# A change to a kernel

A Trainium2 kernel in Tile for eight cores. Each change is traced through the code before it is run; then its result is given, and at the end why.

## The inputs

From the reference program:

~~~python
kernel_name = 'mk_adj_resnorm_d1_adj_r2_368dfd'
_drawn_inputs = setup_float32
def setup_float32(seed: int=0):
    np.random.seed(seed)
    _w = jnp.asarray
    def _rec_inputs():
        import jax
        import jax.numpy as jnp
        _gk = jax.random.key(0)
        x = -0.0005963 + 1.001 * jax.random.normal(jax.random.fold_in(_gk, 1), (2048, 256), jnp.float32)
        _a = jax.random.bernoulli(jax.random.fold_in(_gk, 2), 0.0078125, (2048, 2048))
        _a = jnp.logical_or(_a, jnp.swapaxes(_a, -1, -2))
        _a = jnp.logical_or(_a, jnp.eye(2048, dtype=bool))
        _af = _a.astype(jnp.float32)
        adj = _af
        return (x, adj)
    x, adj = _rec_inputs()
    def _L0_gnn_setup():
        import jax, jax.numpy as jnp
        import numpy as np
        N = 3072
        D_IN = 256
        D_OUT = 256
        DENSITY = 0.005
        key = jax.random.key(0)
        ks = jax.random.split(key, 12)
        x = jax.random.normal(ks[0], (N, D_IN), dtype=jnp.float32)
        adj_a = (jax.random.uniform(ks[1], (N, N)) < DENSITY).astype(jnp.float32)
        adj_b = (jax.random.uniform(ks[2], (N, N)) < DENSITY).astype(jnp.float32)
        W_sa = jax.random.normal(ks[3], (D_IN, D_OUT), dtype=jnp.float32) * (1.414 / np.sqrt(D_IN + D_OUT))
        a_sa = jax.random.normal(ks[4], (1, 2 * D_OUT), dtype=jnp.float32) * (1.414 / np.sqrt(1 + 2 * D_OUT))
        stdv = 1.0 / np.sqrt(D_OUT)
        W_gcnb = jax.random.uniform(ks[5], (D_IN, D_OUT), minval=-stdv, maxval=stdv, dtype=jnp.float32)
        b_gcnb = jax.random.uniform(ks[6], (D_OUT,), minval=-stdv, maxval=stdv, dtype=jnp.float32)
        s = 1.0 / np.sqrt(2 * D_IN)
        Wa = jax.random.uniform(ks[7], (1, 2 * D_IN), minval=-s, maxval=s, dtype=jnp.float32)
        ba = jax.random.uniform(ks[8], (1,), minval=-s, maxval=s, dtype=jnp.float32)
        Wb = jax.random.uniform(ks[9], (1, 2 * D_IN), minval=-s, maxval=s, dtype=jnp.float32)
        bb = jax.random.uniform(ks[10], (1,), minval=-s, maxval=s, dtype=jnp.float32)
        return {'x': x, 'adj_a': adj_a, 'adj_b': adj_b, 'W_sa': W_sa, 'a_sa': a_sa, 'W_gcnb': W_gcnb, 'b_gcnb': b_gcnb, 'Wa': Wa, 'ba': ba, 'Wb': Wb, 'bb': bb}
    _L0_gnn_all = _L0_gnn_setup()
    _L0_gnn_in = {k: v for k, v in _L0_gnn_all.items() if k in ('W_sa', 'a_sa', 'W_gcnb', 'b_gcnb', 'Wa', 'ba', 'Wb', 'bb')}
    del _L0_gnn_all
    return {'x': x, 'adj': adj, 'L0_gnn_W_sa': _L0_gnn_in['W_sa'], 'L0_gnn_a_sa': _L0_gnn_in['a_sa'], 'L0_gnn_W_gcnb': _L0_gnn_in['W_gcnb'], 'L0_gnn_b_gcnb': _L0_gnn_in['b_gcnb'], 'L0_gnn_Wa': _L0_gnn_in['Wa'], 'L0_gnn_ba': _L0_gnn_in['ba'], 'L0_gnn_Wb': _L0_gnn_in['Wb'], 'L0_gnn_bb': _L0_gnn_in['bb']}
def setup_float32(seed=0):
    import zlib
    import numpy as np
    out = dict(_drawn_inputs(seed))
    spreads = {}
    factors = {'L0_gnn_a_sa': 5.401, 'L0_gnn_b_gcnb': 8.0, 'L0_gnn_Wa': 4.394}
    for name, (base, spread) in spreads.items():
        noise = np.random.default_rng([zlib.crc32(name.encode()), seed]).standard_normal(out[name].shape)
        drawn = base * np.exp(spread * noise) if base else spread * noise
        out[name] = jnp.asarray(drawn.astype(out[name].dtype))
    for name, factor in factors.items():
        out[name] = (out[name] * factor).astype(out[name].dtype)
    return out
def setup_inputs():
    return {k: jnp.asarray(v).astype(jnp.bfloat16) for k, v in setup_float32(0).items()}
~~~

## The kernel

This version passes the check below.

~~~python
import math
import concourse.bass as bass
import concourse.tile as tile
from concourse import mybir
from concourse.libnrt import ArmIdentity
from concourse.masks import make_identity
from concourse.replica_groups import get_dma_mask_from_physical, logical_to_physical_core_id
BF = mybir.dt.bfloat16
F32 = mybir.dt.float32
ACT = mybir.ActivationFunctionType
ALU = mybir.AluOpType
AX = mybir.AxisListType
P = 128
N = 2048
D = 256
R = 256
NT = N // P
NODE = 128
NWARM = 10
def input_shard_spec():
    return {"adj": (("core_a", "core_b", "hbm"), None)}
def kernel(tc, ins, outs):
    nc = tc.nc
    x, adj = ins["x"], ins["adj"]
    W_sa, a_sa = ins["L0_gnn_W_sa"], ins["L0_gnn_a_sa"]
    W_g, b_g = ins["L0_gnn_W_gcnb"], ins["L0_gnn_b_gcnb"]
    Wa, ba, Wb, bb = (ins["L0_gnn_" + k] for k in ("Wa", "ba", "Wb", "bb"))
    out = outs[0]
    PE, V, S, G = nc.tensor, nc.vector, nc.scalar, nc.gpsimd
    def mm(o, l, r, start=False, stop=False):
        PE.matmul(o, lhsT=l, rhs=r, start=start, stop=stop, skip_group_check=True)
    with (
        tc.sbuf_pool(name="sb", bufs=1) as sb,
        tc.psum_pool(name="ps", bufs=1) as ps,
        tc.manual_schedule(),
    ):
        wsa = sb.tile([P, 2, D], BF, name="wsa")
        acol = sb.tile([P, 4], BF, name="acol")
        arow = sb.tile([1, 2 * D], BF, name="arow")
        xown = sb.tile([P, 2, D], BF, name="xown")
        x_sb = sb.tile([P, NT, D], BF, name="x_sb")
        adj_sb = sb.tile([P, 2, N], BF, name="adj_sb")
        wgx = sb.tile([P, 2, D + 2], BF, name="wgx")
        brow = sb.tile([P, D + 2], BF, name="brow")
        wc = sb.tile([P, 2, 4], BF, name="wc")
        wcol = sb.tile([P, 2, 4], BF, name="wcol")
        slp = sb.tile([P, 2, 2], BF, name="slp")
        ident = sb.tile([P, P], BF, name="ident")
        ones = sb.tile([P, R], BF, name="ones")
        mhalf = sb.tile([P, 2], F32, name="mhalf")
        lneps = sb.tile([P, 1], F32, name="lneps")
        every = [sb.tile([P, 7, D], BF, name=f"every{t}") for t in range(2)]
        mine = [sb.tile([P, D], BF, name=f"mine{t}") for t in range(2)]
        st = sb.tile([P, 2, 9], F32, name="st")
        junk = sb.tile([P, 1], F32, name="junk")
        sro = sb.tile([P, 2], F32, name="sro")
        srg = sb.tile([P, 8, 2], F32, name="srg")
        dhg = [sb.tile([P, 8, D + 2], BF, name=f"dhg{t}") for t in range(2)]
        def load_x(eng, lo, hi):
            eng.dma_start(out=x_sb[:, lo:hi, :], in_=x[P * lo : P * hi, :].rearrange("(t p) d -> p t d", p=P))
        def load_adj(eng, q):
            eng.dma_start(
                out=adj_sb[:, :, 512 * q : 512 * q + 512],
                in_=adj[:, 512 * q : 512 * q + 512].rearrange("(t p) j -> p t j", t=2),
            )
        nc.sync.dma_start(out=wsa[:], in_=W_sa.rearrange("(c p) d -> p c d", p=P))
        load_adj(nc.sync, 0)
        nc.sync.dma_start(out=arow[:], in_=a_sa[:, :])
        pid = S.partition_id()
        S.dma_start(out=xown[:], in_=x[bass.ds(pid * R, R), :].rearrange("(t p) d -> p t d", t=2))
        load_x(nc.sync, 0, 4)
        load_adj(nc.sync, 1)
        load_adj(nc.sync, 2)
        load_x(nc.sync, 4, 8)
        load_x(nc.sync, 8, 12)
        V.memset(ones[:], 1.0)
        V.memset(brow[:], 0.0)
        make_identity(nc, ident[:])
        G.memset(mhalf[:], -0.5)
        G.memset(lneps[:], math.log(1e-5))
        S.activation(junk[:], lneps[:], ACT.Exp)
        for t in range(2):
            V.memset(every[t][:], 0.0)
        V.memset(st[:, :, 6:8], 0.0)
        V.memset(st[:, :, 8:9], 4e-5 * D)
        pm = ps.tile([P, 512], F32, name="pm")
        psl = ps.tile([P, 512], F32, name="psl")
        pT = ps.tile([P, 2, R], F32, name="pT")
        pz = [ps.tile([P, 512], F32, name=f"pz{t}") for t in range(2)]
        def tr_tile(dt, name):
            return ps.tile([P, 1024 if dt == BF else 512], dt, name=name, tag="tr", bufs=3)
        adjT = sb.tile([P, NT, R], BF, name="adjT")
        e1 = sb.tile([P, NT, R], BF, name="e1")
        dm = sb.tile([P, NT, R], BF, name="dm")
        e2 = sb.tile([P, NT, R], BF, name="e2")
        down = sb.tile([P, 2], F32, name="down")
        dho = [sb.tile([P, D + 2], BF, name=f"dho{t}") for t in range(2)]
        xTo = sb.tile([P, 2, R], BF, name="xTo")
        eps = sb.tile([P, 2], F32, name="eps")
        wsaT = sb.tile([P, 2, D], BF, name="wsaT")
        Tb = sb.tile([P, 2, R], BF, name="Tb")
        gate = sb.tile([P, 2, 2], F32, name="gate")
        v1 = sb.tile([P, 2, D], F32, name="v1")
        rs = sb.tile([P, 2], F32, name="rs")
        iga = sb.tile([P, 2], F32, name="iga")
        x2 = sb.tile([P, 2, D], BF, name="x2")
        mv = sb.tile([P, 2, 2], F32, name="mv")
        rstd = sb.tile([P, 2], F32, name="rstd")
        z = [sb.tile([P, D], F32, name=f"z{t}") for t in range(2)]
        th = [sb.tile([P, D], BF, name=f"th{t}") for t in range(2)]
        y = [sb.tile([P, D], BF, name=f"y{t}") for t in range(2)]
        pas = {}
        def warm(n):
            for _ in range(n):
                mm(pz[1][:, 0:R], ones[:, 0:P], ones[:], start=True, stop=True)
        def nsr(j):
            return srg[:, j // 2, j % 2 : j % 2 + 1]
        def adj_transposes(q, lo=0, hi=4, into=None):
            dst = tr_tile(BF, f"pa{q}")[:] if into is None else into
            for u in range(lo, hi):
                pas[4 * q + u] = dst
                j = 4 * q + u
                for t in range(2):
                    PE.transpose(
                        dst[:, u * R + t * P : u * R + t * P + P], adj_sb[:, t, j * P : j * P + P], ident[:]
                    )
        def adj_evac(q, copy, lo=0, hi=4):
            copy(adjT[:, 4 * q + lo : 4 * q + hi, :].rearrange("p t i -> p (t i)"), pas[4 * q + lo][:, R * lo : R * hi])
        def t_mms(q, lo=0, hi=4):
            for j in range(4 * q + lo, 4 * q + hi):
                for c in range(2):
                    mm(pT[:, c, :], x_sb[:, j, c * P : c * P + P], adjT[:, j, :],
                       start=j == 0 and c == 0, stop=j == NT - 1)
        def p_mms(t, par, qs=range(4)):
            for j in (4 * q + 2 * u + par for q in qs for u in range(2)):
                mm(pz[0][:, 0 : D + 1], e2[:, j, 0:P], dhg[par][:, j // 2, 0 : D + 1], start=j == 0, stop=j == NT - 1)
        def p_last(par, lo):
            n = D // 2 + (lo > 0)
            for j in (4 * q + 2 * u + par for q in range(4) for u in range(2)):
                mm(pl[lo > 0][:, 0:n], e2[:, j, P:R], dhg[par][:, j // 2, lo : lo + n],
                   start=j == 0, stop=j == NT - 1)
        def exps(par, qs):
            for j in (4 * q + 2 * u + par for q in qs for u in range(2)):
                S.activation(e1[:, j, :], psl[:, 0:R], ACT.Exp, bias=nsr(j))
        def masks(q):
            js = slice(4 * q, 4 * q + 4)
            V.tensor_scalar(dm[:, js, :], adjT[:, js, :], 0.0, None, op0=ALU.not_equal)
        def mins(par, q):
            w = (slice(None), slice(4 * q + par, 4 * q + 4, 2), slice(None))
            V.tensor_tensor(e2[w], e1[w], dm[w], op=ALU.min)
        def own_rows(t):
            if t == 0:
                S.activation(dho[t][:, 0:D], pz[t][:, 0:D], ACT.Copy, scale=down[:, t : t + 1])
            else:
                V.tensor_scalar(dho[t][:, 0:D], pz[t][:, 0:D], down[:, t : t + 1], None, op0=ALU.mult)
            G.tensor_copy(dho[t][:, D : D + 2], down[:, t : t + 1].to_broadcast([P, 2]))
        def spread(t):
            return cc.remote_dma_broadcast_einops(
                dhg[t][:], dho[t][:], remote_sem=cc.sems[1 + t], repeat="R p f -> S p R f"
            )
        with tc.collective(replica_groups=[list(range(8))], shared_outs=[srg[:], dhg[0][:], dhg[1][:]], sems=3) as cc:
            for o, src in enumerate((ba, bb)):
                G.dma_start(out=brow[0:1, D + o : D + o + 1], in_=src.rearrange("(o d) -> o d", o=1))
            warm(NWARM)
            ptw = tr_tile(BF, "ptw")
            for dc in range(2):
                for kc in range(2):
                    PE.transpose(
                        ptw[:, dc * D + kc * P : dc * D + kc * P + P], wsa[:, kc, dc * P : dc * P + P], ident[:]
                    )
            V.tensor_copy(wsaT[:].rearrange("p a b -> p (a b)"), ptw[:, 0:512])
            adj_transposes(0, 0, 2)
            pac = pm[:, 8:12]
            for c in range(4):
                mm(pac[:, c : c + 1], arow[:, P * c : P * c + P], ones[0:1, 0:1], start=c == 0, stop=True)
            V.tensor_copy(acol[:], pac)
            adj_evac(0, S.copy, 0, 2)
            pxo = [tr_tile(BF, "pxo"), pz[0][:].bitcast(BF)]
            for kc in range(2):
                for t in range(2):
                    PE.transpose(pxo[kc][:, t * P : t * P + P], xown[:, t, kc * P : kc * P + P], ident[:])
            pw = pm[:, 16:20].rearrange("p (k s) -> p k s", k=2)
            for kc in range(2):
                for dc in range(2):
                    mm(pw[:, kc, :], wsaT[:, dc, kc * P : kc * P + P],
                       acol[:].rearrange("p (s c) -> p c s", s=2)[:, dc, :],
                       start=kc == 0 and dc == 0, stop=dc == 1)
            V.tensor_copy(xTo[:, 0, :], pxo[0][:, 0:R])
            V.tensor_scalar(wcol[:, :, 0:2], pw, -0.99, None, op0=ALU.mult)
            V.tensor_copy(xTo[:, 1, :], pxo[1][:, 0:R])
            V.scalar_tensor_tensor(
                wcol[:, :, 2:4], in0=pw, scalar=-0.99, in1=wcol[:, :, 0:2], op0=ALU.mult, op1=ALU.subtract
            )
            V.tensor_scalar(x2[:], xown[:], 2.0, None, op0=ALU.mult)
            adj_transposes(0, 2, 4, into=tr_tile(BF, "pa0b")[:])
            adj_evac(0, S.copy, 2, 4)
            t_mms(0, 0, 1)
            psc = pm[:, 32:36].rearrange("p (t s) -> p t s", t=2)
            for t in range(2):
                for k, (kc, v) in enumerate(((0, 0), (1, 0), (0, 2), (1, 2))):
                    mm(psc[:, t, :], xTo[:, kc, t * P : t * P + P], wcol[:, kc, v : v + 2],
                       start=t == 0 and k == 0, stop=k == 3)
            V.tensor_copy(sro[:], psc[:, :, 1])
            V.memset(adj_sb[:, 0, 1536:1537], 0.0)
            t_mms(0, 1, 2)
            inc = cc.remote_dma_broadcast_einops(srg[:], sro[:], remote_sem=cc.sems[0], repeat="R p f -> S p R f")
            load_adj(nc.sync, 3)
            load_x(nc.sync, 12, 16)
            with nc.allow_non_contiguous_dma(reason="small columns"):
                for g, w in enumerate((Wa, Wb)):
                    nc.sync.dma_start(out=wc[:, g, :], in_=w.rearrange("o (c p) -> p (o c)", p=P))
            nc.sync.dma_start(out=wgx[:, :, 0:D], in_=W_g.rearrange("(c p) d -> p c d", p=P))
            nc.sync.dma_start(out=brow[0:1, 0:D], in_=b_g.rearrange("(o d) -> o d", o=1))
            V.tensor_copy(slp[:, :, 0], psc[:, :, 0])
            V.tensor_tensor(slp[:, :, 1], psc[:, :, 0], slp[:, :, 0], op=ALU.subtract)
            S.activation(down[:], psc[:, :, 1], ACT.Exp, scale=0.01 / 0.99)
            for t in range(2):
                for kc in range(2):
                    mm(pz[t][:, 0:D], xTo[:, kc, t * P : t * P + P], wsa[:, kc, :], start=kc == 0, stop=kc == 1)
            own_rows(0)
            own_rows(1)
            inc0 = spread(0)
            adj_transposes(1)
            adj_evac(1, V.tensor_copy)
            for t in range(2):
                for v in range(2):
                    mm(psl[:, t * P : t * P + P], slp[:, t, v : v + 1].to_broadcast([P, P]), ident[:],
                       start=t == 0 and v == 0, stop=v == 1)
            S.activation(eps[:], psc[:, :, 0], ACT.Exp, bias=lneps[:], scale=-0.01 / 0.99)
            cc.wait_inc(cc.sems[0], inc, acquire=[srg[:]])
            exps(0, range(4))
            adj_transposes(2)
            adj_evac(2, V.tensor_copy)
            G.tensor_copy(junk[:], e1[:, 8, 0:1])
            incs = [inc0, spread(1)]
            G.tensor_copy(wgx[:, :, D : D + 2], wc[:, :, 0:2].rearrange("p g c -> p c g"))
            for t in range(2):
                cc.wait_inc(cc.sems[1 + t], incs[t], acquire=[dhg[t][:]])
        with tc.collective(replica_groups=[list(range(8))], shared_outs=[every[0][:], every[1][:]], sems=4) as cc:
            t_mms(0, 2, 4)
            t_mms(1)
            adj_transposes(3)
            t_mms(2)
            masks(0)
            masks(1)
            mins(0, 0)
            mins(0, 1)
            adj_evac(3, V.tensor_copy)
            t_mms(3)
            masks(2)
            mins(0, 2)
            masks(3)
            mins(0, 3)
            exps(1, range(4))
            V.tensor_copy(Tb[:].rearrange("p a b -> p (a b)"), pT[:].rearrange("p a b -> p (a b)"))
            for q in range(4):
                mins(1, q)
            pl = [tr_tile(F32, "pl"), pz[1]]
            sums = [pz[0][:, D : D + 1], pz[1][:, D // 2 : D // 2 + 1]]
            pv = [tr_tile(F32, f"pv{t}") for t in range(2)]
            def value_bias(t):
                mm(pv[t][:, 0 : D + 2], ones[:, 0:P], brow[:], start=True)
                for c in range(2):
                    mm(pv[t][:, D : D + 2], xTo[:, c, t * P : t * P + P], wc[:, :, 2 + c])
            def value_mms(t):
                for c in range(2):
                    mm(pv[t][:, 0 : D + 2], Tb[:, c, t * P : t * P + P], wgx[:, c, :], stop=c == 1)
            def gates(t):
                S.activation(gate[:, t, :], pv[t][:, D : D + 2], ACT.Tanh, scale=0.5)
                G.tensor_scalar(gate[:, t, :], gate[:, t, :], 1.0, 1e-20, op0=ALU.add, op1=ALU.max)
            def value_scale(t):
                S.activation(v1[:, t, :], pv[t][:, 0:D], ACT.Copy, scale=gate[:, t, 1:2])
            p_mms(0, 0)
            value_bias(0)
            value_bias(1)
            value_mms(0)
            value_mms(1)
            p_mms(0, 1)
            for lo in (D // 2, 0):
                for par in range(2):
                    p_last(par, lo)
            def row_scale(t):
                V.scalar_tensor_tensor(
                    rs[:, t : t + 1], in0=sums[t], scalar=eps[:, t : t + 1], in1=iga[:, t : t + 1],
                    op0=ALU.add, op1=ALU.mult,
                )
            def row_inv(t):
                V.reciprocal(rs[:, t : t + 1], rs[:, t : t + 1])
            def gated(t, lo, hi, src):
                V.scalar_tensor_tensor(
                    z[t][:, lo:hi], in0=src, scalar=rs[:, t : t + 1], in1=v1[:, t, lo:hi], op0=ALU.mult, op1=ALU.add
                )
            def squash(t):
                S.activation(th[t][:], z[t][:], ACT.Tanh, scale=0.25)
            def norm_y(t):
                V.tensor_tensor(y[t][:], th[t][:], x2[:, t, :], op=ALU.add)
            def norm_aggr(t):
                V.bn_aggr(mv[:, t, :], st[:, t, :])
                if t == 0:
                    G.tensor_tensor(rstd[:, 0:1], mv[:, 0, 1:2], mhalf[:, 0:1], op=ALU.pow)
                else:
                    S.activation(rstd[:, 1:2], mv[:, 1, 1:2], ACT.Abs_reciprocal_sqrt)
            def norm_out(t):
                (V if t else G).tensor_scalar(
                    mine[t][:], y[t][:], mv[:, t, 0:1], rstd[:, t : t + 1], op0=ALU.subtract, op1=ALU.mult
                )
            def send(t):
                for arm in tc.SwitchCoreId([mybir.EngineType.Pool], n=NODE):
                    rank = arm.logical % 8
                    base = arm.logical - rank
                    if rank == 0:
                        if t == 0:
                            cc.wait_entry_barrier(synchronizes=[every[0][:], every[1][:]])
                        incs = 0
                        for r in range(1, 8):
                            m = get_dma_mask_from_physical(logical_to_physical_core_id(base + r), arm.pa.phys)
                            incs += m.bit_count()
                        cc.wait_inc(cc.sems[t], incs, acquire=[every[t][:]])
                    else:
                        dst = ArmIdentity(logical_to_physical_core_id(base), n=NODE)
                        m = get_dma_mask_from_physical(arm.pa.phys, dst.pa.phys)
                        cc.remote_dma(
                            every[t][:, rank - 1, :], mine[t][:], remote_sem=cc.sems[t], local_sem=cc.sems[2 + t],
                            pid=dst.pa.pnc, routing_id=dst.pa.rid, dma_engine_mask=m,
                        )
            def sends_done():
                for arm in tc.SwitchCoreId([mybir.EngineType.Pool], n=NODE):
                    rank = arm.logical % 8
                    if rank:
                        dst = logical_to_physical_core_id(arm.logical - rank)
                        m = get_dma_mask_from_physical(arm.pa.phys, dst)
                        for t in range(2):
                            cc.wait_inc(cc.sems[2 + t], m.bit_count(), acquire_for_writing=[mine[t][:]])
            for t in range(2):
                gates(t)
            value_scale(0)
            value_scale(1)
            V.reciprocal(iga[:], gate[:, :, 0])
            row_scale(0)
            row_inv(0)
            gated(0, 0, D, pz[0][:, 0:D])
            squash(0)
            row_scale(1)
            row_inv(1)
            norm_y(0)
            gated(1, D // 2, D, pl[1][:, 0 : D // 2])
            V.bn_stats(st[:, 0, 0:6], y[0][:])
            norm_aggr(0)
            gated(1, 0, D // 2, pl[0][:, 0 : D // 2])
            squash(1)
            norm_out(0)
            send(0)
            norm_y(1)
            V.bn_stats(st[:, 1, 0:6], y[1][:])
            norm_aggr(1)
            norm_out(1)
            send(1)
            sent = G.memset(junk[:], 0.0)
            sends_done()
        oview = out.rearrange("(r t p) d -> t p r d", t=2, p=P)
        for t in range(2):
            nc.sync.dma_start(out=oview[t, :, 0, :], in_=mine[t][:])
        stores = [nc.sync.dma_start(out=oview[t, :, 1:8, :], in_=every[t][:]) for t in range(2)]
        tc.add_manual_dep(stores[0].ins, sent.ins.name,
            mybir.DependencyInfo(mybir.DependencyClass.Sync, mybir.DependencyReason.DATA), reason="sends first")
~~~

## The check

Each version is built for the chip and then run in the instruction-level simulator with its race detector on. The run must end, and the outputs must be finite and agree with the reference within bounds. A version can fail by a data race, a semaphore race, a deadlock, NaN or inf, wrong values, a read of memory that it has not written, or a refusal by the build. The simulator fills memory that was never written with NaN and refuses most reads of bytes that still belong to an earlier tile. Tile gives a tile its slot at its first write; tiles of one tag take their slots in the order in which the code first writes them, while other ready work may be reordered; a deadlock over slots is found when the kernel is built.

## Change 1, to the kernel above

~~~diff
--- before.py
+++ after.py
@@ -53,6 +53,7 @@
         mine = [sb.tile([P, D], BF, name=f"mine{t}") for t in range(2)]
         st = sb.tile([P, 2, 9], F32, name="st")
         junk = sb.tile([P, 1], F32, name="junk")
+        junk2 = sb.tile([P, 1], F32, name="junk2")
         sro = sb.tile([P, 2], F32, name="sro")
         srg = sb.tile([P, 8, 2], F32, name="srg")
         dhg = [sb.tile([P, 8, D + 2], BF, name=f"dhg{t}") for t in range(2)]
@@ -101,8 +102,8 @@
         Tb = sb.tile([P, 2, R], BF, name="Tb")
         gate = sb.tile([P, 2, 2], F32, name="gate")
         v1 = sb.tile([P, 2, D], F32, name="v1")
+        iga = sb.tile([P, 2], F32, name="iga")
         rs = sb.tile([P, 2], F32, name="rs")
-        iga = sb.tile([P, 2], F32, name="iga")
         x2 = sb.tile([P, 2, D], BF, name="x2")
         mv = sb.tile([P, 2, 2], F32, name="mv")
         rstd = sb.tile([P, 2], F32, name="rstd")
@@ -131,13 +132,10 @@
                 for c in range(2):
                     mm(pT[:, c, :], x_sb[:, j, c * P : c * P + P], adjT[:, j, :],
                        start=j == 0 and c == 0, stop=j == NT - 1)
-        def p_mms(t, par, qs=range(4)):
+        def p_mms(t, par, lo, qs=range(4)):
+            n = D // 2 + (lo > 0)
             for j in (4 * q + 2 * u + par for q in qs for u in range(2)):
-                mm(pz[0][:, 0 : D + 1], e2[:, j, 0:P], dhg[par][:, j // 2, 0 : D + 1], start=j == 0, stop=j == NT - 1)
-        def p_last(par, lo):
-            n = D // 2 + (lo > 0)
-            for j in (4 * q + 2 * u + par for q in range(4) for u in range(2)):
-                mm(pl[lo > 0][:, 0:n], e2[:, j, P:R], dhg[par][:, j // 2, lo : lo + n],
+                mm(pzh[t][lo > 0][:, 0:n], e2[:, j, t * P : t * P + P], dhg[par][:, j // 2, lo : lo + n],
                    start=j == 0, stop=j == NT - 1)
         def exps(par, qs):
             for j in (4 * q + 2 * u + par for q in qs for u in range(2)):
@@ -145,8 +143,8 @@
         def masks(q):
             js = slice(4 * q, 4 * q + 4)
             V.tensor_scalar(dm[:, js, :], adjT[:, js, :], 0.0, None, op0=ALU.not_equal)
-        def mins(par, q):
-            w = (slice(None), slice(4 * q + par, 4 * q + 4, 2), slice(None))
+        def mins(par, q, lo=0, hi=R):
+            w = (slice(None), slice(4 * q + par, 4 * q + 4, 2), slice(lo, hi))
             V.tensor_tensor(e2[w], e1[w], dm[w], op=ALU.min)
         def own_rows(t):
             if t == 0:
@@ -253,10 +251,12 @@
             mins(0, 3)
             exps(1, range(4))
             V.tensor_copy(Tb[:].rearrange("p a b -> p (a b)"), pT[:].rearrange("p a b -> p (a b)"))
-            for q in range(4):
+            for q in range(2):
                 mins(1, q)
-            pl = [tr_tile(F32, "pl"), pz[1]]
-            sums = [pz[0][:, D : D + 1], pz[1][:, D // 2 : D // 2 + 1]]
+            for q in range(2, 4):
+                mins(1, q, 0, P)
+            pzh = [[pm, pz[0]], [tr_tile(F32, "pl"), pz[1]]]
+            sums = [pz[t][:, D // 2 : D // 2 + 1] for t in range(2)]
             pv = [tr_tile(F32, f"pv{t}") for t in range(2)]
             def value_bias(t):
                 mm(pv[t][:, 0 : D + 2], ones[:, 0:P], brow[:], start=True)
@@ -270,15 +270,22 @@
                 G.tensor_scalar(gate[:, t, :], gate[:, t, :], 1.0, 1e-20, op0=ALU.add, op1=ALU.max)
             def value_scale(t):
                 S.activation(v1[:, t, :], pv[t][:, 0:D], ACT.Copy, scale=gate[:, t, 1:2])
-            p_mms(0, 0)
-            value_bias(0)
-            value_bias(1)
-            value_mms(0)
-            value_mms(1)
-            p_mms(0, 1)
+            for q in range(4):
+                for lo in (D // 2, 0):
+                    p_mms(0, 0, lo, (q,))
+            for t in range(2):
+                value_bias(t)
+            for t in range(2):
+                value_mms(t)
+            for lo in (D // 2, 0):
+                p_mms(0, 1, lo)
             for lo in (D // 2, 0):
                 for par in range(2):
-                    p_last(par, lo)
+                    p_mms(1, par, lo)
+            def seen(t):
+                V.tensor_copy(junk2[:], v1[:, t, 0:1])
+            def gate_inv(t):
+                V.reciprocal(iga[:, t : t + 1], gate[:, t, 0:1])
             def row_scale(t):
                 V.scalar_tensor_tensor(
                     rs[:, t : t + 1], in0=sums[t], scalar=eps[:, t : t + 1], in1=iga[:, t : t + 1],
@@ -286,12 +293,13 @@
                 )
             def row_inv(t):
                 V.reciprocal(rs[:, t : t + 1], rs[:, t : t + 1])
-            def gated(t, lo, hi, src):
+            def gated(t, lo):
                 V.scalar_tensor_tensor(
-                    z[t][:, lo:hi], in0=src, scalar=rs[:, t : t + 1], in1=v1[:, t, lo:hi], op0=ALU.mult, op1=ALU.add
+                    z[t][:, lo : lo + D // 2], in0=pzh[t][lo > 0][:, 0 : D // 2], scalar=rs[:, t : t + 1],
+                    in1=v1[:, t, lo : lo + D // 2], op0=ALU.mult, op1=ALU.add,
                 )
-            def squash(t):
-                S.activation(th[t][:], z[t][:], ACT.Tanh, scale=0.25)
+            def squash(t, lo):
+                S.activation(th[t][:, lo : lo + D // 2], z[t][:, lo : lo + D // 2], ACT.Tanh, scale=0.25)
             def norm_y(t):
                 V.tensor_tensor(y[t][:], th[t][:], x2[:, t, :], op=ALU.add)
             def norm_aggr(t):
@@ -301,7 +309,7 @@
                 else:
                     S.activation(rstd[:, 1:2], mv[:, 1, 1:2], ACT.Abs_reciprocal_sqrt)
             def norm_out(t):
-                (V if t else G).tensor_scalar(
+                V.tensor_scalar(
                     mine[t][:], y[t][:], mv[:, t, 0:1], rstd[:, t : t + 1], op0=ALU.subtract, op1=ALU.mult
                 )
             def send(t):
@@ -331,23 +339,33 @@
                         m = get_dma_mask_from_physical(arm.pa.phys, dst)
                         for t in range(2):
                             cc.wait_inc(cc.sems[2 + t], m.bit_count(), acquire_for_writing=[mine[t][:]])
-            for t in range(2):
-                gates(t)
+            for src in (sro, dho[0], dho[1]):
+                G.memset(src[:, 0:1], 0.0)
+            gates(0)
             value_scale(0)
+            gates(1)
             value_scale(1)
-            V.reciprocal(iga[:], gate[:, :, 0])
+            mins(1, 2, P, R)
+            gate_inv(0)
+            mins(1, 3, P, R)
             row_scale(0)
+            gate_inv(1)
             row_inv(0)
-            gated(0, 0, D, pz[0][:, 0:D])
-            squash(0)
+            seen(0)
+            gated(0, D // 2)
+            squash(0, D // 2)
+            gated(0, 0)
+            squash(0, 0)
+            seen(1)
+            norm_y(0)
             row_scale(1)
+            V.bn_stats(st[:, 0, 0:6], y[0][:])
             row_inv(1)
-            norm_y(0)
-            gated(1, D // 2, D, pl[1][:, 0 : D // 2])
-            V.bn_stats(st[:, 0, 0:6], y[0][:])
             norm_aggr(0)
-            gated(1, 0, D // 2, pl[0][:, 0 : D // 2])
-            squash(1)
+            gated(1, D // 2)
+            squash(1, D // 2)
+            gated(1, 0)
+            squash(1, 0)
             norm_out(0)
             send(0)
             norm_y(1)
~~~

### Trace

1. The diff, hunk by hunk.
- A new SBUF tile `junk2`, [P,1] F32.
- `iga` is declared before `rs`.
- `p_mms` and `p_last` merge into `p_mms(t, par, lo, qs)`, which writes `pzh[t][lo > 0]` from `e2[:, j, t*P : t*P+P]`.
- `mins` gains a column range `lo, hi`.
- In the second collective, `mins(1, 2)` and `mins(1, 3)` cover only columns 0:P at the old place. `pzh` uses `pm`, `pz[0]`, the `tr` tile `pl` and `pz[1]`. `sums` moves to column 128 of both `pz` tiles.
- The t = 0 product calls are split into halves, and `seen` and `gate_inv` are new.
- `gated` and `squash` work on halves.
- `norm_out(0)` moves to V.
- The tail gains three G memsets, and `mins(1, 2, P, R)` and `mins(1, 3, P, R)` among the V work.

2. `junk2` and the swap of `iga` and `rs`. `junk2` costs 4 bytes of data per partition, a small growth. Its only writer is `V.tensor_copy(junk2[:], v1[:, t, 0:1])` and nothing reads it. `v1` is written by `value_scale(t)` before each `seen(t)`. The swap changes only declaration order.

3. Shapes of the new `p_mms`. For lo = 128, n = 128 + 1 = 129, and the moving operand is `dhg[par][:, j // 2, 128:257]`. Local column 128 is column 256 = D, the first of the two columns that `G.tensor_copy(dho[t][:, D : D + 2], ...)` fills with `down`. So `sums[t] = pz[t][:, 128:129]` is the row sum. For lo = 0, n = 128, columns 0:128. The halves match what `gated(t, lo)` reads, `pzh[t][lo > 0][:, 0:128]`.

4. Do accumulation groups share a bank? `pm`, `pz[0]`, `pl` and `pz[1]` are each 512 F32, one 2 KiB bank. The interleaving `for q ... for lo ...` alternates between `pz[0]` and `pm`. First trip, q = 0: j = 0, 2 into `pz[0]` with start at j = 0, then j = 0, 2 into `pm` with start at j = 0. Last trip of parity 0: j = 12, 14. Parity 1 then runs j = 1 to 15 with stop at 15. Each bank sees one start. The Trainium skill's PSUM page says that the first matmul clears the bits of its own bank only, so the two groups leave each other alone.

5. Is older data in `pm` still needed when `pm` is overwritten? The last readers of `psc` are `sro`, `slp`, `down` and `eps`, all in the first collective and all traced earlier. `S.activation(eps[:], psc[:, :, 0], ...)` is such a tracked reader, so the overwrite waits on it. For `pz[0]`, the reader of the old contents is `own_rows(0)`, also earlier.

6. Tag `tr`, bufs=3. After `pa3`, the tiles are `pl`, `pv0`, `pv1`. First writes come from `value_bias(0)`, `value_bias(1)`, then `p_mms(1, 0, 0)` into `pl`. Those are three tiles for three slots; the releases they need are by the `ptw`, `pxo` and `pa` tiles, whose readers all precede. `adj_evac(3)` is the last of them. No cycle shows.

7. Now the split `mins`. Which e2 bytes does each call write? `w` selects rows `4*q+par : 4*q+4 : 2`. For par = 1: q = 0 gives j = 1, 3; q = 1 gives 5, 7; q = 2 gives 9, 11; q = 3 gives 13, 15. At the old place, q = 0, 1 write columns 0:256, and q = 2, 3 write only 0:128 by `mins(1, q, 0, P)`. So `e2[:, 9, 128:256]`, and the same columns of 11, 13 and 15, are left unwritten there. Parity 0 is complete: `mins(0, 0)` to `mins(0, 3)` use the defaults 0 and R.

8. Who reads those columns, and where in the code? `p_mms(0, 1, lo)` has t = 0 and reads `e2[:, j, 0:128]`, all written. The next loop is `for lo in (D // 2, 0): for par in range(2): p_mms(1, par, lo)`, with t = 1, reading `e2[:, j, 128:256]`.
- par = 0, lo = 128: j = 0, 2, ..., 14, all written.
- par = 1, lo = 128, first trip: j = 1, written by `mins(1, 0)`. Middle trip: j = 9, stationary operand `e2[:, 9, 128:256]`. Last trip: j = 15, `e2[:, 15, 128:256]`.

9. Does any earlier line write `e2[:, 9, 128:256]`? The only writer of `e2` is `mins`. The missing half is `mins(1, 2, P, R)`, which stands after `value_scale(1)`, below the whole p_mms section and below the function definitions. The first collective does not touch `e2`. The tile has its own name in a bufs=1 pool, and nothing memsets it.

10. Could the later `mins` still be run first, since V and PE are independent queues? Dependencies are recorded from the order in which the code issues the instructions: matmul j = 9 reads the bytes, then `mins(1, 2, P, R)` writes them. That is a write-after-read edge, so V waits for PE, the wrong way round for the data. PE has no edge to wait for that write. The read therefore precedes the write on every schedule.

11. What follows from it? The bytes of `e2[:, 9, P:R]` have never been written, so the matmul takes fill of NaN as weights. Were the read let through, NaN would enter `pz[1]` at all its columns, then `rs[:, 1]`, `z[1]`, `y[1]` and `mine[1]`. The same occurs for lo = 0 into `pl`. The root is a read of unwritten memory, met before any output.

12. Is there a deadlock instead? `mins(1, 2, P, R)` on V waits for PE matmuls. Those matmuls wait on `dhg`, earlier `mins` and slots, none of which comes from V work behind that point. No cycle forms.

13. The remaining places. `gate_inv(t)` reads `gate[:, t, 0:1]` after `gates(t)`, and `row_scale(t)` follows it. `squash` halves follow `gated` halves; `norm_y` needs both and comes after. `norm_out` on V takes SBUF operands and pointer scalars `mv` and `rstd`, legal there; `send(0)` on G then depends on V through `mine[0]`. The G memsets overwrite column 0 of `sro` and `dho`, the sources of the earlier broadcasts. Whether the builder orders them against the local reads of those remote sends is not shown by the printed lines; `sro` and `dho` are not reread by compute afterwards.

14. Weighing. One fault is certain on every schedule: the t = 1, par = 1 matmuls for j = 9, 11, 13, 15 read `e2` columns 128:256 before their only writers, `mins(1, 2, P, R)` and `mins(1, 3, P, R)`. The memsets on sent buffers are at most a possibility and come in no earlier certain failure. The forecast is a failure by reading memory never written, with NaN in the t = 1 half as the symptom should the read itself pass unrefused.

Verdict before the run: it reads memory that it has not written, or goes out of bounds (chance of passing: 3 in 100).

### Result

The version read memory that it had not written, or went out of bounds.

~~~text
concourse.bass_interp.WorkerFailure: Worker process crashed during simulation: 1 (exit code 1), 3 (exit code 1), 6 (exit code 1), 7 (exit code 1), 8 (exit code 1)
Worker 1 raised RuntimeError: Attempt to read data for sbuf tensor e2_160 (id: 35) accessed memory that's uninitialized
(The other workers' errors are in this exception's `raised`, and on stderr.)
~~~

## Trying a fix

Steps 7 to 10 found this fault. The message's `e2_160` is the tile `e2`; its unwritten bytes are columns P:R of j = 9, 11, 13 and 15. The calls `p_mms(1, 1, lo)` must be issued after `mins(1, 2, P, R)` and `mins(1, 3, P, R)`.

~~~diff
--- before.py
+++ after.py
@@ -280,7 +280,4 @@
             for lo in (D // 2, 0):
                 p_mms(0, 1, lo)
-            for lo in (D // 2, 0):
-                for par in range(2):
-                    p_mms(1, par, lo)
             def seen(t):
                 V.tensor_copy(junk2[:], v1[:, t, 0:1])
@@ -349,4 +346,7 @@
             gate_inv(0)
             mins(1, 3, P, R)
+            for lo in (D // 2, 0):
+                for par in range(2):
+                    p_mms(1, par, lo)
             row_scale(0)
             gate_inv(1)
~~~

Every read of the late half of `e2` now follows its write in the code, so the matmuls wait for V. The order within each queue stays the same, and `sums[1]` and both halves are still produced before `row_scale(1)` and `gated(1, ...)`. Tag `tr` still sees `pv0`, `pv1`, `pl`. The remaining risk is the three G memsets over broadcast sources, which the first fault may have hidden; tracked sends would make them wait, so a pass is likelier. Chance of passing: 84 in 100.

The patched version passed the check.

The pass confirms that no read of `e2` now precedes its write; no chip ran it. The patch cures the fault and keeps the split `mins`. The parity 0 calls move too, though all their columns were written, but no other TensorE instruction lies between the two places, so no order is added. The two late `mins` could instead go before the t = 1 loop, which would put `mins(1, 3, P, R)` ahead of `gate_inv(0)`.

## Why change 1 failed

Tile takes dependencies from the order of the code: a read waits only for writes that stand before it, and a later write waits for the read. Steps 8 to 10 apply that rule to the kernel's lines. Before the change, `for q in range(4): mins(1, q)` wrote all 256 columns of every odd j ahead of the first product.

A chip would be harmed too: the matmul would multiply by whatever SBUF held, so the sums of the second row tile could be wrong. That was not run.

The trace in hindsight. The forecast was right, by the right cause. Steps 7 to 10 decided it, and they hold. Step 6 holds as well: the first writes come in the order `pv0`, `pv1`, `pl`, and the patched version keeps that order. Step 1 reads as though both sums moved to column 128; the sum in `pz[1]` already stood at `D // 2`, and only the one in `pz[0]` moved, from column `D`. Nothing in the verdict rests on it.

Step 13 left open whether the memsets on `sro` and `dho` are ordered against the sends. The patched version keeps those lines and passes, so the check found no fault there.

To carry over. When a write over a tile is split into column ranges and one part is moved later, list every reader of each range and check that it is issued after that range's own write, since Tile orders a read only behind writes that precede it in the code.
